# A change to a kernel

A Trainium2 kernel in raw Bass. Each change is traced through the code before it is run; then its result is given, and at the end why.

## The inputs

From the reference program:

~~~python
kernel_name = 'mk_xattn_seq_d2_seqx_r8_9a1179'
~~~

The reference program's inputs, by name, type and shape:

~~~text
x: float32 [4, 256, 256]
ctx_1024: float32 [4, 1601, 128]
mask_BxS2_bk0: bool [4, 1601]
L0_xattn_ln_q_g: float32 [256]
L0_xattn_ln_q_b: float32 [256]
L0_xattn_Wq: float32 [256, 1024]
L0_xattn_Wkv: float32 [128, 2048]
L0_xattn_Wo: float32 [1024, 256]
L0_xattn_attn_gate: float32 [1]
L0_xattn_ln_ff_g: float32 [256]
L0_xattn_ln_ff_b: float32 [256]
L0_xattn_W1: float32 [256, 1024]
L0_xattn_W2: float32 [1024, 256]
L0_xattn_ff_gate: float32 [1]
L1_xattn_W_mem: float32 [256, 128]
L1_xattn_W_gate: float32 [256, 512]
L1_xattn_b_gate: float32 [256]
L1_xattn_norm_w: float32 [256]
~~~

## The kernel

This version passes the check below. Parts that the changes do not touch are left out, as marked.

~~~python
import concourse.bass as bass
from concourse import mybir
from contextlib import ExitStack
F32 = mybir.dt.float32
F32R = mybir.dt.float32r
U8 = mybir.dt.uint8
ACT = mybir.ActivationFunctionType
ALU = mybir.AluOpType
AX = mybir.AxisListType
P = 128
BIG = 2.0 ** 100
RECIPROCAL_PARTS = 4
PAIRS = 8
KEY_GROUPS = 7
# ... lines 15 to 30 left out
def full_phase(j):
    units = range(4) if j % 2 == 0 else range(4, KEY_GROUPS)
# ... lines 33 to 52 left out
def cross_attention_kernel(nc, x, media, media_mask, ln_q_g, ln_q_b, Wq, Wkv, Wo, attn_gate,
                           ln_ff_g, ln_ff_b, W1, W2, ff_gate, W_mem, W_gate, b_gate, norm_w, out):
    BATCH, TOK, DIM = x.shape
    KEYS, MED = media.shape[1:]
# ... lines 57 to 59 left out
    QT = TOK // P
    DT = DIM // P
    FT = FF // P
    KT = -(-KEYS // P)
    TAIL = KEYS - (KT - 1) * P
    GROUPS = -(-KT // 2)
    KPAD = KEYS + KEYS % 2
# ... lines 67 to 73 left out
    TURN = 3
    TUNITS = -(-KT // TURN)
# ... lines 76 to 78 left out
    BODY = body_order()
    FIRST = first_order(BODY)
    LAST = [k for i in BODY if i[1] < AHEAD[i[0]] for k in [i] + items(LAST_EXTRAS.get(i, ""))]
# ... lines 82 to 85 left out
        for item in BODY:
# ... lines 87 to 98 left out
    def bank_of(order, item):
        return FIRST_BANKS.get(item, BANK[item]) if order is FIRST else BANK[item]
# ... lines 101 to 108 left out
        for item in order:
# ... lines 110 to 118 left out
    IN_LAST, _ = occupants(LAST, held)
    x_v = x.rearrange("b (t p) d -> b p t d", p=P)
    out_v = out.rearrange("b (t p) d -> b p t d", p=P)
    media_full = media[:, 0:(KT - 1) * P, :].rearrange("b (t p) e -> b p t e", p=P)
# ... lines 123 to 128 stand in the diff
            return ctx.enter_context(nc.sbuf_tensor(name, shape, dt))
        def ph(name, shape, dt=F32):
            return phase.enter_context(nc.sbuf_tensor(name, shape, dt))
        def sem(name):
            return ctx.enter_context(nc.semaphore(name))
        ident = sb("ident", [P, P])
# ... lines 135 to 146 left out
        mt_hi, mt_lo = ph("mt_hi", [MED, KPAD], F32R), ph("mt_lo", [MED, KPAD], F32R)
        mt = ph("mt", [MED, KEYS])
        wq = ph("wq", [P, DT, INNER])
        mask8 = ph("mask8", [P, BATCH, KEYS], U8)
        k_hi, k_lo = ph("k_hi", [P, 2, KPAD], F32R), ph("k_lo", [P, 2, KPAD], F32R)
        q_hi, q_lo = ph("q_hi", [P, PAIRS, TOK], F32R), ph("q_lo", [P, PAIRS, TOK], F32R)
        maskrow = ph("maskrow", [P, KPAD], F32R)
# ... lines 154 to 160 stand in the diff
        z = ph("z", [P, QT, DIM])
        zt = ph("zt", [P, DT, TOK])
        v = ph("v", [P, 2, KT, 2 * P])
        ring = ph("ring", [P, GROUPS, 2, 2, TOK])
        raw_kv = ring[:, 0:2, :, :, :].rearrange("p g h i q -> p (g h i q)")
        acc = ph("acc", [P, 2, 2, TOK])
# ... lines 167 to 184 left out
        nats = [nat0, nat1]
        def lanes(name, shape, dt=F32):
            return [ph(f"{name}{lane}", shape, dt) for lane in range(LANES)]
# ... lines 188 to 190 left out
        mts_hi, mts_lo = lanes("t_mt_hi", [MED, KPAD], F32R), lanes("t_mt_lo", [MED, KPAD], F32R)
        gms_hi, gms_lo = lanes("t_gm_hi", [MED, TOK], F32R), lanes("t_gm_lo", [MED, TOK], F32R)
        p1s = lanes("t_p1", [P, QT, KPAD])
        pts = lanes("t_pt", [P, KT, TOK])
        uts = lanes("t_u", [MED, TOK])
        cxs = lanes("t_cx", [P, QT, DIM])
        gxs = lanes("t_gx", [P, QT, DIM])
        gate_s = lanes("t_gate", [P, QT, DIM])
# ... lines 199 to 204 stand in the diff
        l1rec = lanes("t_rec", [P, QT])
        l1sum = lanes("t_sum", [P, QT])
        ctx.enter_context(phase)
        psum = ctx.enter_context(nc.psum_tensor("psum", [P, 4096], F32))
        score_set = [psum[:, 1024 * i:1024 * (i + 1)] for i in range(2)]
        aux = [psum[:, 512 * i:512 * (i + 1)] for i in range(4, 8)]
        aux_pair = [psum[:, 1024 * i:1024 * (i + 1)].rearrange("p (h n) -> p h n", h=2) for i in (2, 3)]
        lane_psum = [psum[:, 2048 * lane:2048 * (lane + 1)] for lane in range(LANES)]
        lane_bank = [[lane_psum[lane][:, 512 * i:512 * (i + 1)] for i in range(4)] for lane in range(LANES)]
        assert BANK["A", 6] == 0 and BANK["A", 7] == BANK["R", 7] == 3 and BANK["O", 0] == 2
        turn_psum = [score_set[1][:, 0:512], score_set[1][:, 512:1024], aux[0], aux[1]]
        gate_psum, wctx_psum = score_set[0], aux[0]
        first_hidden = psum[:, 2560:3584]
        ff2_psum = [aux[2], aux[3], aux[2], aux[3]]
# ... lines 219 to 225 stand in the diff
               "o_full": 1,
# ... lines 227 to 239 stand in the diff
        S.update({(n, lane): sem(f"s_{n}_{lane}") for n in LANE_NAMES for lane in range(LANES)})
        S.update({(n, part): sem(f"s_{n}_{part}") for n in ("wk_in", "wv_in", "wq_in") for part in range(2)})
        TAIL_STEPS = 3 * LANES
        ROUNDS = BATCH // LANES
        def need(eng, name, it, per, k):
            if it * per + k > 0:
                eng.wait_ge(S[name], it * per + k)
        def upto(eng, name, b, k):
            if b * PER[name] + k > 0:
                eng.wait_ge(S[name], b * PER[name] + k)
        def emptied(eng, b, item):
            kind, n = item[0], item[1]
            if kind == "K":
                upto(eng, "k_lo", b, n * NCH + item[2] + 1)
            elif kind == "V":
                upto(eng, "v_in", b, n * GROUPS + item[2] + 1)
            elif kind == "M":
# ... lines 257 to 262 stand in the diff
                upto(eng, "od_in", b, n + 1)
            elif kind == "W":
                upto(eng, "zt_in", b, n + 1)
            elif kind == "G":
                upto(eng, "q_lo", b, n + 1)
            elif kind == "O":
                upto(eng, "x1_ready", b, n + 1)
        def split_mm(dst, parts):
            for n, (a, m) in enumerate(parts):
                mm = nc.tensor.matmul(dst, a, m, start=(n == 0), stop=(n == len(parts) - 1))
# ... lines 273 to 275 left out
        def rows_of(t):
            return P if t < KT - 1 else TAIL
        def turned(u):
            return u * TURN * P, min((u + 1) * TURN * P, KEYS)
        block = ctx.enter_context(nc.Block())
        @block.sync
        def _(sp):
            sp.dma_start(mask8[:, 0, :], media_mask[0:1, :].broadcast_to([P, KEYS])).then_inc(S["mask0_in"], 16)
            sp.dma_start(nat0[:, 0:2 * TURN, :], media_full[0, :, 0:2 * TURN, :]).then_inc(S["media0_in"], 16)
            sp.dma_start(nat0[:, 2 * TURN:KT - 1, :], media_full[0, :, 2 * TURN:KT - 1, :]).then_inc(S["media_in"], 16)
            sp.dma_start(nat0[0:TAIL, KT - 1, :], media_tail[0, :, :]).then_inc(S["media_in"], 16)
            wq_v = Wq.rearrange("(t p) n -> p t n", p=P)
            for part, w in enumerate((slice(0, NEAR), slice(NEAR, INNER))):
                sp.dma_start(raw_kv[:, w], Wkv[:, w]).then_inc(S["wk_in", part], 16)
                sp.dma_start(wq[:, :, w], wq_v[:, :, w]).then_inc(S["wq_in", part], 16)
                sp.dma_start(raw_kv[:, INNER:2 * INNER][:, w], Wkv[:, INNER:2 * INNER][:, w]).then_inc(S["wv_in", part], 16)
            sp.dma_start(wo[:, :, :], Wo.rearrange("(t p) n -> p t n", p=P)).then_inc(S["weights_in"], 16)
            for i in range(1, BATCH):
                sp.dma_start(xs[:, i, :, :], x_v[i, :, :, :]).then_inc(S["x_in"], 16)
                sp.dma_start(mask8[:, i, :], media_mask[i:i + 1, :].broadcast_to([P, KEYS])).then_inc(S["x_in"], 16)
            for dst, src in (
                (gates[:, 0:1], attn_gate.rearrange("(a n) -> a n", a=1).broadcast_to([P, 1])),
# ... lines 298 to 308 stand in the diff
            for dst, src in (
                (raw_wg[:, :, :], W_gate.rearrange("(t p) n -> p t n", p=P)),
                (wm[:, :, :], W_mem.rearrange("(t p) n -> p t n", p=P)),
                (bgate[:, :], b_gate.rearrange("(a n) -> a n", a=1).broadcast_to([P, DIM])),
            ):
                sp.dma_start(dst, src).then_inc(S["gate_weights_in"], 16)
# ... lines 315 to 318 left out
            ):
                sp.dma_start(dst, src).then_inc(S["late_weights_in"], 16)
            def store(it):
                for lane in range(LANES):
                    for t in range(QT):
                        need(sp, ("out_ready", lane), it, QT, t + 1)
# ... lines 325 to 330 stand in the diff
                        .then_inc(S["media_in", lane], 16)
                    sp.dma_start(nats[lane][0:TAIL, KT - 1, :], media_tail[it * LANES + lane, :, :])\
                        .then_inc(S["media_in", lane], 16)
                if it:
                    store(it - 1)
            store(ROUNDS - 1)
            for lane in range(LANES):
                sp.wait_ge(S["out_stored", lane], 16 * QT * ROUNDS)
        @block.gpsimd
        def _(pool):
            nc.gpsimd.memset(ident[:, :], 0.0).then_inc(S["identity"], 1)
# ... lines 342 to 394 left out
        def _(act):
# ... lines 396 to 401 left out
            def gelu(i, half):
                act.wait_ge(S["ff_hidden"], 2 * i + half + 1)
                if half == 0 and i >= LANES:
                    act.wait_ge(S["ff_out"], i - LANES + 1)
# ... lines 406 to 408 left out
            def x2_turned(i):
                act.wait_ge(S["x2t_psum"], i + 1)
                nc.scalar.copy(zts[i][:, :, :], x2t_bank[i].rearrange("p (t q) -> p t q", t=DT))\
                    .then_inc(S["x2t_ready"], 1)
            def memory_hi(i):
                act.wait_ge(S["gm_psum"], i + 1)
                nc.scalar.activation(gms_hi[i % LANES][:, :], gm_bank[i][:, 0:TOK], ACT.Copy, scale=L1_SCALE)\
                    .then_inc(S["gm_hi_ready"], 1)
            def tanh(it, lane, tiles=range(QT)):
                for t in tiles:
                    need(act, ("ctx_ready", lane), it, QT, t + 1)
                    nc.scalar.activation(gate_s[lane][:, t, :], gate_s[lane][:, t, :],
                                         ACT.Tanh, scale=0.5).then_inc(S["gate_ready", lane], 1)
            def softmax(it, lane, t):
                need(act, ("l1_max", lane), it, QT, t + 1)
# ... lines 424 to 431 stand in the diff
                    nc.scalar.copy(pts[lane][0:r, 2 * u:2 * u + w, :],
                                   lane_bank[lane][u % 4][0:r, 0:w * TOK].rearrange("p (t q) -> p t q", t=w))\
                        .then_inc(S["pt_act", lane], 1)
            def u_in(it, lane, tiles=(0, 1)):
                c0, c1 = tiles[0] * P, (tiles[-1] + 1) * P
                need(act, ("u_psum", lane), it, QT, tiles[-1] + 1)
                nc.scalar.copy(uts[lane][:, c0:c1], lane_bank[lane][3][:, c0:c1]).then_inc(S["u_ready", lane], len(tiles))
            def finish(it, lane, tiles=range(QT)):
                for t in tiles:
                    need(act, ("fused_ready", lane), it, QT, t + 1)
                    nc.scalar.activation(squares[lane][:, t, :], fuseds[lane][:, t, :], ACT.Square,
# ... lines 443 to 450 stand in the diff
                    .then_inc(S["norms_in"], 16)
            def attention(b, order):
                if order is FIRST:
                    act.wait_ge(S["norms_psum"], 1)
                    nc.scalar.copy(norms[:, :, :], score_set[0][:, 0:4 * DT].rearrange("p (a t) -> p a t", a=4))\
                        .then_inc(S["norms_ready"], 1)
                    act.wait_ge(S["norms_ready"], 1)
                for item in order:
                    kind, n = item[0], item[1]
                    if kind in USES_BANK:
                        bank = aux[bank_of(order, item)]
                    if kind == "B":
# ... lines 463 to 469 stand in the diff
                        upto(act, "mt_mixed", b, NCH * n + item[2] + 1)
                        nc.scalar.copy(mt_hi[:, c0:c1], mt[:, c0:c1]).then_inc(S["mt_hi"], 1)
# ... lines 472 to 479 stand in the diff
                        r = (slice(32, 64), slice(96, 128))[item[2]]
                        nc.scalar.activation(maskrow[r, 0:KEYS], inv8[r, :], ACT.Copy, scale=-BIG)\
                            .then_inc(S["maskrow_ready"], 1)
                    elif kind == "W":
                        upto(act, "w_full", b, n + 1)
                        for t in range(DT):
                            last = nc.scalar.activation(zt[:, t, :], bank[:, t * TOK:(t + 1) * TOK], ACT.Identity,
                                                        scale=norms[:, 0, t:t + 1], bias=norms[:, 1, t:t + 1])
                        last.then_inc(S["zt_in"], 1)
                    elif kind == "G":
# ... lines 490 to 492 left out
                        nc.scalar.activation(q_hi[:, m:m + 2, :], bank.rearrange("p (a q) -> p a q", a=2),
                                             ACT.Copy, scale=qs[:, 0:1]).then_inc(S["q_hi"], 1)
                    elif kind == "K":
                        c0, c1 = CHUNKS[item[2]]
                        upto(act, "k_full", b, n * NCH + item[2] + 1)
                        nc.scalar.copy(k_hi[:, n % 2, c0:c1], bank[:, 0:c1 - c0]).then_inc(S["k_hi"], 1)
# ... lines 499 to 506 left out
                    elif kind == "R":
                        upto(act, "r_full", b, n + 1)
                        nc.scalar.copy(nm[:, :], bank[:, 0:TOK]).then_inc(S["nm_in"], 1)
                    elif kind == "D":
                        upto(act, "ad_full", b, n + 1)
                        upto(act, "ot_ready", b, n)
                        nc.scalar.copy(od[:, :], aux[BANK[("A", n)]]).then_inc(S["od_in"], 1)
# ... lines 514 to 543 left out
            turned_in(3)
            x2_turned(0)
# ... lines 546 to 583 stand in the diff
            nc.vector.memset(ones[:, :], 1.0)
            nc.vector.memset(maskrow[0:32, :].bitcast(F32), 1.0 / 32)
            nc.vector.memset(maskrow[64:96, :].bitcast(F32), 1.0 / 32)
            nc.vector.memset(negl[:, :, :, HD // 2:HD].bitcast(F32), 1.0 / 32)
            nc.vector.memset(mt_hi[:, KEYS:KPAD].bitcast(F32), 0.0)
            nc.vector.memset(mt_lo[:, KEYS:KPAD].bitcast(F32), 0.0).then_inc(S["consts"], 1)
            dve.wait_ge(S["identity"], 3)
            nc.vector.tensor_copy(identr[:, :], ident[:, :]).then_inc(S["consts"], 1)
# ... lines 592 to 611 left out
            def ff_sum(i):
                dve.wait_ge(S["ff_out"], i + 1)
                for t in range(QT):
                    last = nc.vector.scalar_tensor_tensor(xs[:, i, t, :], ff2_psum[i][:, t * DIM:(t + 1) * DIM],
                                                          gates[:, 1:2], xs[:, i, t, :], ALU.mult, ALU.add)
                last.then_inc(S["x2_ready"], 1)
            def memory_lo(i):
                dve.wait_ge(S["gm_hi_ready"], i + 1)
                nc.vector.scalar_tensor_tensor(gms_lo[i % LANES][:, :], gm_bank[i][:, 0:TOK], L1_SCALE,
                                               gms_hi[i % LANES][:, :].bitcast(F32), ALU.mult, ALU.subtract)\
                    .then_inc(S["gm_lo_ready"], 1)
# ... lines 623 to 631 stand in the diff
                    last = nc.vector.reduce_max(l1top[lane][:, half:half + 1], lane_psum[lane][:, c0:c1], axis=AX.X)
                tail_step(last)
                nc.vector.tensor_scalar(l1max[lane][:, t:t + 1], l1top[lane][:, 0:1], l1top[lane][:, 1:2], -1.0,
                                        ALU.max, ALU.mult).then_inc(S["l1_max", lane], 1)
            def probabilities_in(it, lane):
                for u in range(1, GROUPS, 2):
                    need(dve, ("pt_psum", lane), it, GROUPS, u + 1)
                    nc.vector.tensor_copy(pts[lane][:, 2 * u:2 * u + 2, :],
                                          lane_bank[lane][u % 4].rearrange("p (t q) -> p t q", t=2))\
                        .then_inc(S["pt_dve", lane], 1)
            def context(it, lane, tiles=range(QT)):
                need(dve, ("gx_ready", lane), it, 1, 1)
                for t in tiles:
                    need(dve, ("ctx_psum", lane), it, QT, t + 1)
                    bank = lane_bank[lane][2 + t]
                    nc.vector.tensor_scalar(cxs[lane][:, t, :], bank[:, 0:DIM], l1rec[lane][:, t:t + 1], None, ALU.mult)
                    nc.vector.scalar_tensor_tensor(gate_s[lane][:, t, :], bank[:, DIM:2 * DIM], l1rec[lane][:, t:t + 1],
                                                   gxs[lane][:, t, :], ALU.mult, ALU.add)\
                        .then_inc(S["ctx_ready", lane], 1)
            def gate_of_tokens(it, lane):
                if it == 0 and lane == 0:
                    dve.wait_ge(S["gate_weights_in"], 16 * 3)
                need(dve, ("l1_exp", lane), it, QT, QT)
                tail_step(nc.vector.reciprocal(l1rec[lane][:, :], l1den[lane][:, :]))
                need(dve, ("gx_psum", lane), it, 1, 1)
                nc.vector.tensor_tensor(gxs[lane][:, :, :], lane_bank[lane][1].rearrange("p (t d) -> p t d", t=QT),
                                        bgate[:, :].unsqueeze(1).broadcast_to([P, QT, DIM]), ALU.add)\
                    .then_inc(S["gx_ready", lane], 1)
            def fuse(it, lane, tiles=range(QT)):
                for t in tiles:
                    need(dve, ("gate_ready", lane), it, QT, t + 1)
                    tail_step(nc.vector.scalar_tensor_tensor(fuseds[lane][:, t, :], gate_s[lane][:, t, :], 1.0,
                                                             cxs[lane][:, t, :], ALU.add, ALU.mult))
                    nc.vector.scalar_tensor_tensor(fuseds[lane][:, t, :], fuseds[lane][:, t, :], 0.5,
                                                   xs[:, it * LANES + lane, t, :], ALU.mult, ALU.add)\
                        .then_inc(S["fused_ready", lane], 1)
            def mean_square(it, lane, tiles=range(QT)):
                for t in tiles:
                    need(dve, ("square_ready", lane), it, QT, t + 1)
                    nc.vector.tensor_scalar(var[:, lane, t:t + 1], l1sum[lane][:, t:t + 1], 1.0 / DIM, RMS_EPS,
                                            ALU.mult, ALU.add).then_inc(S["ssq_ready", lane], 1)
            def result(it, lane, tiles=range(QT)):
                need(dve, ("out_stored", lane), it, 16 * QT, 0)
                for t in tiles:
                    need(dve, ("rms_ready", lane), it, QT, t + 1)
                    nc.vector.scalar_tensor_tensor(ress[lane][:, t, :], fuseds[lane][:, t, :],
                                                   rstd[:, lane, t:t + 1], normw[:, :],
                                                   ALU.mult, ALU.mult).then_inc(S["out_ready", lane], 1)
            def attention(b, order):
# ... lines 681 to 685 left out
                for item in order:
# ... lines 687 to 715 left out
                    elif kind == "T":
                        c0, c1 = turned(item[2])
                        upto(dve, "t_full", b, n * TUNITS + item[2] + 1)
                        nc.vector.scalar_tensor_tensor(mt[:, c0:c1], mask8[:, b + 1, c0:c1], msum[:, 1:2],
                                                       bank[:, 0:c1 - c0], ALU.max, ALU.mult).then_inc(S["mt_in"], 1)
# ... lines 721 to 734 left out
                    elif kind == "Q":
# ... lines 736 to 738 left out
                        nc.vector.scalar_tensor_tensor(q_lo[:, m:m + 2, :], bank.rearrange("p (a q) -> p a q", a=2),
                                                       qs[:, 0:1], q_hi[:, m:m + 2, :].bitcast(F32),
                                                       ALU.mult, ALU.subtract).then_inc(S["q_lo"], 1)
# ... lines 742 to 767 left out
                    elif kind == "U":
# ... lines 769 to 773 left out
                        nc.vector.tensor_tensor(acc[0:TAIL, :, 0, :], acc[0:TAIL, :, 0, :],
                                                ring[0:TAIL, GROUPS - 1, :, 0, :], ALU.add).then_inc(S["acc_ready"], 1)
                    elif kind == "E":
# ... lines 777 to 779 left out
                        nc.vector.reciprocal(rec[:, i * w:(i + 1) * w], od[:, TOK + i * w:TOK + (i + 1) * w])\
                            .then_inc(S["rec_ready"], 1)
                    elif kind == "F":
# ... lines 783 to 785 left out
                        nc.vector.tensor_tensor(ot[:, n % PAIRS, :], od[:, 0:TOK], rec[:, :], ALU.mult)\
                            .then_inc(S["ot_ready"], 1)
                    elif kind == "H":
# ... lines 789 to 793 left out
                        last.then_inc(S["x1_ready"], 1)
# ... lines 795 to 806 left out
            dve.wait_ge(S["x1_ready"], BATCH)
            statistics(BATCH - 1)
            for lane in range(LANES):
                nc.vector.memset(mts_hi[lane][:, KEYS:KPAD].bitcast(F32), 0.0)
                nc.vector.memset(mts_lo[lane][:, KEYS:KPAD].bitcast(F32), 0.0).then_inc(S["pad_ready", lane], 1)
            normalised(BATCH - 1)
            dve.wait_ge(S["wctx_psum"], 1)
            nc.vector.tensor_copy(wctx[:, :], wctx_psum).then_inc(S["wctx_ready"], 1)
            ff_sum(0)
# ... lines 816 to 865 stand in the diff
            HEAD_ROWS = (slice(0, HD), slice(HD, P))
            pe.wait_ge(S["identity"], 3)
            def transpose_tokens(dst, src):
                for t in range(DT):
                    for q in range(QT):
                        last = nc.tensor.transpose(dst[:, t * TOK + q * P:t * TOK + (q + 1) * P],
# ... lines 872 to 890 left out
            def hidden(i, half):
                pe.wait_ge(S["ff_zt"], i + 1)
                if (i, half) == (0, 0):
                    pe.wait_ge(S["late_weights_in"], 16 * 3)
# ... lines 895 to 906 left out
            def ff_out(i):
                if i == 0:
                    pe.wait_ge(S["x1_ready"], BATCH)
                elif i >= 2:
                    pe.wait_ge(S["x2_ready"], i - 1)
                for t in range(QT):
                    for f in range(FT):
                        if t == 0 and f % 4 == 0:
                            pe.wait_ge(S["ff_gelu"], 2 * i + f // 4 + 1)
                        last = mm(ff2_psum[i][:, t * DIM:(t + 1) * DIM], gts[i % LANES][:, f, t * P:(t + 1) * P],
                                  w2[:, f, :], start=(f == 0), stop=(f == FT - 1))
                last.then_inc(S["ff_out"], 1)
            def turn_x2(i):
                pe.wait_ge(S["x2_ready"], i + 1)
                if i == 0:
                    pe.wait_ge(S["wctx_ready"], 1)
                elif i == 1:
                    pe.wait_ge(S["x2t_ready"], 1)
                transpose_tokens(x2t_bank[i], xs[:, i, :, :]).then_inc(S["x2t_psum"], 1)
            def turned_memory(i):
                pe.wait_ge(S["x2t_ready"], i + 1)
                if i == 0:
                    pe.wait_ge(S["ff_zt"], BATCH)
                elif i == 1:
                    pe.wait_ge(S["gm_lo_ready"], 1)
# ... lines 932 to 945 stand in the diff
                    pe.wait_ge(S["pad_ready", lane], 1)
                else:
                    need(pe, ("l1_exp", lane), it, QT, t)
                q = slice(t * P, (t + 1) * P)
                hi, lo = mts_hi[lane], mts_lo[lane]
                for n, c0 in enumerate(range(0, KPAD, 512)):
# ... lines 952 to 957 stand in the diff
                    if c1 in (1024, KPAD):
                        last.then_inc(S["l1_scores", lane], 1)
            def turn_probabilities(it, lane):
                need(pe, ("l1_exp", lane), it, QT, QT)
                for u in range(GROUPS):
# ... lines 963 to 966 left out
                    for i, t in enumerate(range(2 * u, min(2 * u + 2, KT))):
                        r = rows_of(t)
                        for q in range(QT):
                            c0 = i * TOK + q * P
                            last = nc.tensor.transpose(lane_bank[lane][u % 4][0:r, c0:c0 + P],
                                                       p1s[lane][:, q, t * P:t * P + r], ident[:, :])
                    last.then_inc(S["pt_psum", lane], 1)
            def weighted_media(it, lane, parts=((0, TOK),)):
                for c0, c1 in parts:
                    for t in range(KT):
                        r = rows_of(t)
                        last = mm(lane_bank[lane][3][:, c0:c1], nats[lane][0:r, t, :], pts[lane][0:r, t, c0:c1],
                                  start=(t == 0), stop=(t == KT - 1))
                    last.then_inc(S["u_psum", lane], (c1 - c0) // P)
            def combine_weights():
                pe.wait_ge(S["wg_ready"], 1)
                pe.wait_ge(S["ff_zt"], 3)
                for t in range(DT):
                    nc.tensor.transpose(wctx_psum[:, t * P:(t + 1) * P], wm[:, t, :], ident[:, :])
                for t in range(DT):
                    last = mm(wctx_psum[:, DIM:2 * DIM], wm[:, t, :], wg[:, DT + t, :], start=(t == 0), stop=(t == DT - 1))
                last.then_inc(S["wctx_psum"], 1)
            def context(it, lane, tiles=range(QT)):
                for q in tiles:
                    need(pe, ("u_ready", lane), it, QT, q + 1 if len(tiles) == 1 else QT)
                    mm(lane_bank[lane][2 + q], uts[lane][:, q * P:(q + 1) * P], wctx[:, :], start=True, stop=True)\
                        .then_inc(S["ctx_psum", lane], 1)
            def gate_of_tokens(it, lane):
                for q in range(QT):
                    for t in range(DT):
                        last = mm(lane_bank[lane][1][:, q * DIM:(q + 1) * DIM],
                                  zts[it * LANES + lane][:, t, q * P:(q + 1) * P], wg[:, t, :],
                                  start=(t == 0), stop=(t == DT - 1))
                last.then_inc(S["gx_psum", lane], 1)
            def attention(b, order):
# ... lines 1002 to 1006 left out
                for item in order:
# ... lines 1008 to 1083 left out
                    elif kind == "S":
# ... lines 1085 to 1095 left out
                        tiles = range(2 * g, min(2 * g + 2, KT))
# ... lines 1097 to 1154 left out
            turn_x2(0)
            ff_out(1)
            hidden(3, 0)
            turned_memory(0)
            turn_x2(1)
            hidden(3, 1)
# ... lines 1161 to 1214 stand in the diff
def kernel(**inputs):
    import numpy as _np
# ... lines 1217 to 1230 left out
~~~

## The check

Each version is built for the chip and then run in the instruction-level simulator with its race detector on. The run must end, and the outputs must be finite and agree with the reference within bounds. A version can fail by a data race, a semaphore race, a deadlock, NaN or inf, wrong values, a read of memory that it has not written, or a refusal by the build. The simulator fills memory that was never written with NaN and refuses most reads of bytes that still belong to an earlier tile. The race detector takes semaphore waits and drains, with what follows from them, as order. Queue order serves between TensorE's matmuls and transposes, except in the row-tile case below; on another engine it does not order a compute instruction's write after an earlier compute instruction's read, whatever the distance. It also counts as data races, when nothing orders them, two engines on one PSUM bank and 32-partition quadrant, reads included; two matmuls from different row tiles of one tiling mode into one bank and quadrant; and two Pool instructions in which different Q7 cores both read or both write the same 16 partitions, the cores being counted from each operand's start partition. A wait on an engine's compute instruction covers its earlier compute instructions. Most reads of SBUF or PSUM bytes last written under another tensor's name are refused, padding included.

## Change 1, to the kernel above

~~~diff
--- before.py
+++ after.py
@@ -123,6 +123,7 @@
     media_tail = media[:, (KT - 1) * P:KEYS, :]
     LANES = 2
     assert BATCH % LANES == 0
+    turned_media = nc.dram_tensor("turned_media", [BATCH, MED, KEYS], F32, kind="Internal").ap()
     with ExitStack() as ctx:
         phase = ExitStack()
         def sb(name, shape, dt=F32):
@@ -154,7 +155,8 @@
         inv8 = ph("inv8", [P, KEYS], U8)
         msum = ph("msum", [P, 6])
         part = ph("part", [P, TUNITS])
-        unread = ph("unread", [P, KEYS])
+        rawt = ph("rawt", [P, KEYS])
+        unread = ph("unread", [P, TURN * P])
         qs = ph("qs", [P, 1])
         normrows = ph("normrows", [4 * DT, P])
         identr = ph("identr", [P, P], F32R)
@@ -199,6 +201,7 @@
         fuseds = lanes("t_fused", [P, QT, DIM])
         squares = lanes("t_square", [P, QT, DIM])
         ress = lanes("t_res", [P, QT, DIM])
+        raws = lanes("t_raw", [MED, KEYS])
         l1top = lanes("t_top", [P, 2])
         l1max = lanes("t_max", [P, QT])
         l1den = lanes("t_den", [P, QT])
@@ -219,7 +222,6 @@
         x2t_bank = [aux[0], aux[0], lane_bank[0][0], lane_bank[1][0]]
         gm_bank = [aux[1], aux[1], lane_bank[0][0], lane_bank[1][0]]
         PIECES = [(0, 1024), (1024, 1536), (1536, KEYS)]
-        MEDIA_ORDER = [[(0, 0), (0, 1), (0, 2), (1, 0), (1, 1), (1, 2)], [(0, 0), (1, 0), (0, 1), (0, 2), (1, 1), (1, 2)]]
         PER = {"media_in": 32,
                "t_full": TUNITS, "w_full": 1, "g_full": PAIRS // 2, "k_full": NCH * PAIRS, "v_full": GROUPS * PAIRS // 2,
                "m_full": 2 * SCORE_STEPS * PAIRS, "r_full": PAIRS, "s_full": 2 * GROUPS * PAIRS, "ad_full": PAIRS,
@@ -227,13 +229,13 @@
                "k_hi": NCH * PAIRS, "v_in": GROUPS * PAIRS // 2, "q_hi": PAIRS // 2, "zt_in": 1, "nm_in": PAIRS,
                "p_ready": GROUPS * PAIRS, "od_in": PAIRS, "mt_hi": NCH, "part_in": TUNITS,
                "k_lo": NCH * PAIRS, "m_max": SCORE_STEPS * PAIRS, "m4_ready": PAIRS, "negl_ready": PAIRS,
-               "q_lo": PAIRS // 2, "mt_in": TUNITS, "rec_ready": RECIPROCAL_PARTS * PAIRS, "ot_ready": PAIRS,
+               "q_lo": PAIRS // 2, "mt_in": TUNITS, "raw_in": TUNITS, "raw_out": 16, "rec_ready": RECIPROCAL_PARTS * PAIRS, "ot_ready": PAIRS,
                "x1_ready": 1, "mt_mixed": NCH, "mt_lo": NCH, "inv_ready": 1, "qs_ready": 1, "var_ready": 1, "z_ready": 1,
                "maskrow_ready": 2, "attention_step": 6, "mask_summed": 1,
                "acc_done": (GROUPS - 2) * PAIRS, "acc_folded": PAIRS, "acc_ready": PAIRS, "rstd_ready": 1}
         NAMES = list(PER) + """norms_in norms_psum norms_ready weights_in consts identity kv_hi kv_split
             gates_ready gate_weights_in wg_psum wg_ready wctx_psum wctx_ready late_weights_in ff_var ff_rstd ff_z ff_turned ff_zt ff_hidden ff_gelu ff_out x2_ready x2t_psum x2t_ready gm_psum gm_hi_ready gm_lo_ready x0_in x_in mask0_in media0_in tail_step""".split()
-        LANE_NAMES = """media_in media_t_psum media_hi media_lo pad_ready
+        LANE_NAMES = """media_in raw_back media_hi media_lo pad_ready
             l1_scores l1_max l1_exp pt_psum pt_act pt_dve u_psum u_ready gx_psum gx_ready ctx_psum ctx_ready
             gate_ready fused_ready square_ready ssq_ready rms_ready out_ready out_stored""".split()
         S = {n: sem("s_" + n) for n in NAMES}
@@ -257,6 +259,7 @@
                 upto(eng, "m_max", b, n * SCORE_STEPS + item[2] + 1)
             elif kind == "T":
                 upto(eng, "mt_in", b, n * TUNITS + item[2] + 1)
+                upto(eng, "raw_in", b, n * TUNITS + item[2] + 1)
             elif kind == "R":
                 upto(eng, "nm_in", b, n + 1)
             elif kind == "A":
@@ -298,11 +301,16 @@
                 (gates[:, 1:2], ff_gate.rearrange("(a n) -> a n", a=1).broadcast_to([P, 1])),
             ):
                 sp.dma_start(dst, src).then_inc(S["weights_in"], 16)
+            def keep_turned(b):
+                upto(sp, "raw_in", b, TUNITS)
+                sp.dma_start(turned_media[b, :, :], rawt[:, :]).then_inc(S["raw_out"], 16)
             for b in range(BATCH - 1):
                 upto(sp, "t_full", b, TUNITS)
                 sp.dma_start(nat0[:, 0:KT - 1, :], media_full[b + 1, :, :, :]).then_inc(S["media_in"], 16)
                 sp.dma_start(nat0[0:TAIL, KT - 1, :], media_tail[b + 1, :, :]).then_inc(S["media_in"], 16)
+                keep_turned(b)
             upto(sp, "t_full", BATCH - 1, TUNITS)
+            keep_turned(BATCH - 1)
             upto(sp, "g_full", BATCH - 1, PAIRS // 2)
             upto(sp, "k_full", BATCH - 1, PAIRS * NCH)
             upto(sp, "v_full", BATCH - 1, PAIRS // 2 * GROUPS)
@@ -325,6 +333,12 @@
                         sp.dma_start(out_v[it * LANES + lane, :, t, :], ress[lane][:, t, :])\
                             .then_inc(S["out_stored", lane], 16)
             for it in range(ROUNDS):
+                for lane in range(LANES):
+                    if it == 0 and lane == 0:
+                        sp.wait_ge(S["raw_out"], 16 * BATCH)
+                        sp.wait_ge(S["x1_ready"], BATCH)
+                    need(sp, ("media_lo", lane), it, len(PIECES), 0)
+                    sp.dma_start(raws[lane][:, :], turned_media[it * LANES + lane, :, :]).then_inc(S["raw_back", lane], 16)
                 for lane in range(LANES):
                     need(sp, ("u_psum", lane), it, QT, 0)
                     sp.dma_start(nats[lane][:, 0:KT - 1, :], media_full[it * LANES + lane, :, :, :])\
@@ -424,8 +438,8 @@
                 nc.scalar.activation(p1s[lane][:, t, 0:KEYS], lane_psum[lane][:, 0:KEYS], ACT.Exp,
                                      bias=l1max[lane][:, t:t + 1],
                                      accum_out=l1den[lane][:, t:t + 1]).then_inc(S["l1_exp", lane], 1)
-            def probabilities_in(it, lane):
-                for u in range(0, GROUPS, 2):
+            def probabilities_in(it, lane, units=range(0, GROUPS, 2)):
+                for u in units:
                     need(act, ("pt_psum", lane), it, GROUPS, u + 1)
                     r = rows_of(2 * u)
                     w = 2 if 2 * u + 1 < KT else 1
@@ -443,8 +457,12 @@
                                          accum_out=l1sum[lane][:, t:t + 1]).then_inc(S["square_ready", lane], 1)
             def media_hi(it, lane, piece):
                 c0, c1 = PIECES[piece]
-                need(act, ("media_t_psum", lane), it, len(PIECES), piece + 1)
-                nc.scalar.copy(mts_hi[lane][:, c0:c1], lane_psum[lane][:, c0:c1]).then_inc(S["media_hi", lane], 1)
+                if piece == 0:
+                    need(act, ("raw_back", lane), it, 16, 16)
+                nc.scalar.copy(mts_hi[lane][:, c0:c1], raws[lane][:, c0:c1]).then_inc(S["media_hi", lane], 1)
+            def all_media_hi(i):
+                for piece in range(len(PIECES)):
+                    media_hi(*divmod(i, LANES), piece)
             act.dma_start(xs[:, 0, :, :], x_v[0, :, :, :]).then_inc(S["x0_in"], 16)
             for i, row in enumerate((ln_q_g, ln_q_b, ln_ff_g, ln_ff_b)):
                 act.dma_start(normrows[i * DT:(i + 1) * DT, :], row.rearrange("(t p) -> t p", p=P))\
@@ -463,7 +481,8 @@
                         if order is FIRST:
                             act.wait_ge(S["mask0_in"], 16)
                         upto(act, "qs_ready", b, n)
-                        nc.scalar.activation(unread[:, :], mask8[:, b + 1, :], ACT.Copy, accum_out=msum[:, 0:1])\
+                        upto(act, "raw_out", b, 16)
+                        nc.scalar.activation(rawt[:, :], mask8[:, b + 1, :], ACT.Copy, accum_out=msum[:, 0:1])\
                             .then_inc(S["mask_summed"], 1)
                     elif kind == "P":
                         c0, c1 = REAL_CHUNKS[item[2]]
@@ -472,8 +491,18 @@
                     elif kind == "T":
                         c0, c1 = turned(item[2])
                         upto(act, "mt_in", b, n * TUNITS + item[2] + 1)
-                        nc.scalar.activation(unread[:, c0:c1], mt[:, c0:c1], ACT.Copy,
+                        upto(act, "part_in", b, n * TUNITS + item[2])
+                        nc.scalar.activation(unread[:, 0:c1 - c0], mt[:, c0:c1], ACT.Copy,
                                              accum_out=part[:, item[2]:item[2] + 1]).then_inc(S["part_in"], 1)
+                        if item[2] == 0:
+                            upto(act, "mask_summed", b, n + 1)
+                        kept = [item]
+                        if order is FIRST:
+                            kept = [("T", n, u) for u in range(TUNITS) if u == item[2] - 1 or u == item[2] == TUNITS - 1]
+                        for _, _, u in kept:
+                            c0, c1 = turned(u)
+                            nc.scalar.copy(rawt[:, c0:c1], aux[bank_of(order, ("T", n, u))][:, 0:c1 - c0])\
+                                .then_inc(S["raw_in"], 1)
                     elif kind == "I":
                         upto(act, "inv_ready", b, n + 1)
                         upto(act, "s_full", b, n * PER["s_full"])
@@ -546,38 +575,38 @@
             gelu(3, 0)
             memory_hi(0)
             x2_turned(1)
+            all_media_hi(0)
             gelu(3, 1)
             memory_hi(1)
-            for it in range(ROUNDS):
-                if it:
-                    for lane in range(LANES):
-                        tanh(it - 1, lane)
-                for lane, piece in MEDIA_ORDER[it]:
-                    media_hi(it, lane, piece)
-                for t in range(QT):
-                    for lane in range(LANES):
-                        softmax(it, lane, t)
-                for lane in range(LANES):
+            all_media_hi(1)
+            for t in range(QT):
+                softmax(0, 0, t)
+            for i in range(1, BATCH):
+                it, lane = divmod(i, LANES)
+                before = divmod(i - 1, LANES)
+                probabilities_in(*before, (0, 2))
+                softmax(it, lane, 0)
+                probabilities_in(*before, (4, 6))
+                if i >= 2:
+                    finish(*divmod(i - 2, LANES))
+                if i < BATCH - 1:
+                    all_media_hi(i + 1)
+                softmax(it, lane, 1)
+                if i < BATCH - 1:
+                    x2_turned(i + 1)
+                u_in(*before)
+                if i < BATCH - 1:
+                    memory_hi(i + 1)
+                else:
                     probabilities_in(it, lane)
-                for lane in range(LANES):
-                    if it:
-                        finish(it - 1, lane)
-                if it < ROUNDS - 1:
-                    for lane in range(LANES):
-                        x2_turned(LANES * (it + 1) + lane)
-                        u_in(it, lane)
-                    for lane in range(LANES):
-                        memory_hi(LANES * (it + 1) + lane)
-            last = ROUNDS - 1
-            u_in(last, 0)
-            u_in(last, 1, (0,))
-            tanh(last, 0)
-            tanh(last, 1, (0,))
-            finish(last, 0)
-            u_in(last, 1, (1,))
-            finish(last, 1, (0,))
-            tanh(last, 1, (1,))
-            finish(last, 1, (1,))
+                tanh(*before)
+            finish(*divmod(BATCH - 2, LANES))
+            last = divmod(BATCH - 1, LANES)
+            for t in range(QT):
+                u_in(*last, (t,))
+            for t in range(QT):
+                tanh(*last, (t,))
+                finish(*last, (t,))
         @block.vector
         def _(dve):
             steps = [0, 0]
@@ -623,9 +652,12 @@
             def media_lo(it, lane, piece):
                 c0, c1 = PIECES[piece]
                 need(dve, ("media_hi", lane), it, len(PIECES), piece + 1)
-                nc.vector.tensor_tensor(mts_lo[lane][:, c0:c1], lane_psum[lane][:, c0:c1],
+                nc.vector.tensor_tensor(mts_lo[lane][:, c0:c1], raws[lane][:, c0:c1],
                                         mts_hi[lane][:, c0:c1].bitcast(F32), ALU.subtract)\
                     .then_inc(S["media_lo", lane], 1)
+            def all_media_lo(i):
+                for piece in range(len(PIECES)):
+                    media_lo(*divmod(i, LANES), piece)
             def maximum(it, lane, t):
                 for half, (c0, c1) in enumerate(((0, 1024), (1024, KEYS))):
                     need(dve, ("l1_scores", lane), it, 2 * QT, 2 * t + half + 1)
@@ -816,50 +848,44 @@
             ff_sum(1)
             memory_lo(0)
             memory_lo(1)
+            all_media_lo(0)
             ff_sum(2)
-            for it in range(ROUNDS):
-                for lane, piece in MEDIA_ORDER[it]:
-                    if it or (lane, piece) != (1, 2):
-                        media_lo(it, lane, piece)
-                    if it == 0 and (lane, piece) == (1, 0):
-                        ff_sum(3)
-                maximum(it, 0, 0)
-                if it == 0:
-                    media_lo(it, 1, 2)
-                maximum(it, 1, 0)
-                maximum(it, 0, 1)
-                maximum(it, 1, 1)
-                for lane in range(LANES):
+            all_media_lo(1)
+            maximum(0, 0, 0)
+            ff_sum(3)
+            maximum(0, 0, 1)
+            for i in range(1, BATCH):
+                it, lane = divmod(i, LANES)
+                before = divmod(i - 1, LANES)
+                maximum(it, lane, 0)
+                probabilities_in(*before)
+                gate_of_tokens(*before)
+                if i >= 2:
+                    fuse(*divmod(i - 2, LANES))
+                maximum(it, lane, 1)
+                if i >= 2:
+                    dve.wait_ge(S["late_weights_in"], 16 * 3)
+                    mean_square(*divmod(i - 2, LANES))
+                    result(*divmod(i - 2, LANES))
+                if i < BATCH - 1:
+                    all_media_lo(i + 1)
+                    memory_lo(i + 1)
+                else:
                     probabilities_in(it, lane)
-                if it:
-                    dve.wait_ge(S["late_weights_in"], 16 * 3)
-                    for lane in range(LANES):
-                        fuse(it - 1, lane)
-                    for lane in range(LANES):
-                        mean_square(it - 1, lane)
-                    for lane in range(LANES):
-                        result(it - 1, lane)
-                for lane in range(LANES):
-                    if it < ROUNDS - 1:
-                        memory_lo(LANES * (it + 1) + lane)
-                    gate_of_tokens(it, lane)
-                if it < ROUNDS - 1:
-                    for lane in range(LANES):
-                        context(it, lane)
-            last = ROUNDS - 1
-            context(last, 0)
-            context(last, 1, (0,))
-            fuse(last, 0)
-            fuse(last, 1, (0,))
-            mean_square(last, 0)
-            result(last, 0, (0,))
-            context(last, 1, (1,))
-            mean_square(last, 1, (0,))
-            result(last, 0, (1,))
-            fuse(last, 1, (1,))
-            result(last, 1, (0,))
-            mean_square(last, 1, (1,))
-            result(last, 1, (1,))
+                context(*before)
+            before, last = divmod(BATCH - 2, LANES), divmod(BATCH - 1, LANES)
+            gate_of_tokens(*last)
+            fuse(*before)
+            mean_square(*before)
+            result(*before)
+            context(*last, (0,))
+            context(*last, (1,))
+            fuse(*last, (0,))
+            mean_square(*last, (0,))
+            fuse(*last, (1,))
+            result(*last, (0,))
+            mean_square(*last, (1,))
+            result(*last, (1,))
         @block.tensor
         def _(pe):
             mm = nc.tensor.matmul
@@ -932,14 +958,6 @@
                 for t in range(DT):
                     last = mm(gm_bank[i][:, 0:TOK], wm[:, t, :], zts[i][:, t, :], start=(t == 0), stop=(t == DT - 1))
                 last.then_inc(S["gm_psum"], 1)
-            def turn_media(it, lane, t0, t1):
-                need(pe, ("media_in", lane), it, 32, 32)
-                for t in range(t0, t1):
-                    r = rows_of(t)
-                    last = nc.tensor.transpose(lane_psum[lane][:, t * P:t * P + r], nats[lane][0:r, t, :],
-                                               ident[0:r, 0:r])
-                    if t in (7, 11, KT - 1):
-                        last.then_inc(S["media_t_psum", lane], 1)
             def scores(it, lane, t):
                 if t == 0:
                     pe.wait_ge(S["gm_lo_ready"], it * LANES + lane + 1)
@@ -952,6 +970,10 @@
                     c1 = min(c0 + 512, KPAD)
                     if t == 0 and n != 1:
                         need(pe, ("media_lo", lane), it, len(PIECES), max(n, 1))
+                    if t == 0 and it and n == 0:
+                        need(pe, ("gx_ready", lane), it, 1, 0)
+                    if t == 0 and it and n >= 2:
+                        need(pe, ("ctx_ready", lane), it - 1, QT, n - 1)
                     last = split_mm(lane_psum[lane][:, c0:c1], [(gms_hi[lane][:, q], hi[:, c0:c1]),
                                                                 (gms_hi[lane][:, q], lo[:, c0:c1]),
                                                                 (gms_lo[lane][:, q], hi[:, c0:c1])])
@@ -1161,54 +1183,37 @@
             turned_memory(1)
             ff_out(2)
             pe.wait_ge(S["ff_gelu"], 2 * BATCH)
-            turn_media(0, 0, 0, KT)
+            scores(0, 0, 0)
+            ff_out(3)
+            scores(0, 0, 1)
             pe.wait_ge(S["x2t_ready"], 2)
-            pe.wait_ge(S["gm_lo_ready"], 2)
-            turn_media(0, 1, 0, 8)
-            ff_out(3)
-            pe.wait_ge(S["x2_ready"], 3)
-            turn_media(0, 1, 8, KT - 1)
-            for it in range(ROUNDS):
-                scores(it, 0, 0)
-                if it == 0:
-                    pe.wait_ge(S["x2_ready"], BATCH)
-                    turn_media(0, 1, KT - 1, KT)
-                scores(it, 1, 0)
-                scores(it, 0, 1)
-                scores(it, 1, 1)
-                for lane in range(LANES):
+            pe.wait_ge(S["x2_ready"], BATCH)
+            for i in range(1, BATCH):
+                it, lane = divmod(i, LANES)
+                before = divmod(i - 1, LANES)
+                scores(it, lane, 0)
+                turn_probabilities(*before)
+                need(pe, ("pt_dve", before[1]), before[0], GROUPS // 2, GROUPS // 2)
+                gate_of_tokens(*before)
+                scores(it, lane, 1)
+                need(pe, ("pt_act", before[1]), before[0], GROUPS // 2 + 1, GROUPS // 2 + 1)
+                need(pe, ("media_in", before[1]), before[0], 32, 32)
+                if i < BATCH - 1:
+                    turn_x2(i + 1)
+                weighted_media(*before)
+                if i < BATCH - 1:
+                    turned_memory(i + 1)
+                else:
                     turn_probabilities(it, lane)
-                if it == ROUNDS - 1:
-                    for lane in range(LANES):
-                        need(pe, ("pt_dve", lane), it, GROUPS // 2, GROUPS // 2)
-                        gate_of_tokens(it, lane)
-                for lane in range(LANES):
-                    need(pe, ("pt_act", lane), it, GROUPS // 2 + 1, GROUPS // 2 + 1)
-                    need(pe, ("pt_dve", lane), it, GROUPS // 2, GROUPS // 2)
-                    if it < ROUNDS - 1:
-                        turn_x2(LANES * (it + 1) + lane)
-                        weighted_media(it, lane)
-                if it < ROUNDS - 1:
-                    for lane in range(LANES):
-                        turned_memory(LANES * (it + 1) + lane)
-                        gate_of_tokens(it, lane)
-                    for lane in range(LANES):
-                        context(it, lane)
-                else:
-                    weighted_media(it, 0)
-                    weighted_media(it, 1, ((0, P),))
-                    context(it, 0)
-                    context(it, 1, (0,))
-                    weighted_media(it, 1, ((P, TOK),))
-                    context(it, 1, (1,))
-                if it < ROUNDS - 1:
-                    for lane in range(LANES):
-                        pe.wait_ge(S["gm_lo_ready"], LANES * (it + 1) + lane + 1)
-                        need(pe, ("gx_ready", lane), it, 1, 1)
-                        turn_media(it + 1, lane, 0, 8)
-                    for lane in range(LANES):
-                        need(pe, ("ctx_ready", lane), it, QT, QT)
-                        turn_media(it + 1, lane, 8, KT)
+                context(*before)
+            last = divmod(BATCH - 1, LANES)
+            need(pe, ("pt_dve", last[1]), last[0], GROUPS // 2, GROUPS // 2)
+            gate_of_tokens(*last)
+            need(pe, ("pt_act", last[1]), last[0], GROUPS // 2 + 1, GROUPS // 2 + 1)
+            need(pe, ("media_in", last[1]), last[0], 32, 32)
+            weighted_media(*last, ((0, P), (P, TOK)))
+            context(*last, (0,))
+            context(*last, (1,))
 _INS = ['x', 'ctx_1024', 'mask_BxS2_bk0', 'L0_xattn_ln_q_g', 'L0_xattn_ln_q_b', 'L0_xattn_Wq', 'L0_xattn_Wkv',
         'L0_xattn_Wo', 'L0_xattn_attn_gate', 'L0_xattn_ln_ff_g', 'L0_xattn_ln_ff_b', 'L0_xattn_W1', 'L0_xattn_W2',
         'L0_xattn_ff_gate', 'L1_xattn_W_mem', 'L1_xattn_W_gate', 'L1_xattn_b_gate', 'L1_xattn_norm_w']
~~~

### Trace

1. Hunks in order.
- DRAM `turned_media` [BATCH, MED, KEYS] added.
- `rawt` [P, KEYS] added, `unread` shrinks to [P, 384].
- Lane tiles `raws` [MED, KEYS] added in the second phase.
- `MEDIA_ORDER` removed; semaphores `raw_in` (TUNITS per batch), `raw_out` (16), lane `raw_back` replacing `media_t_psum`.
- `emptied` for T also waits on `raw_in`.
- SP: `keep_turned` stores `rawt`; tail loads `raws[lane]`.
- ACT: `media_hi` reads `raws`; B dumps into `rawt`; T copies its bank into `rawt`; tail reordered.
- DVE: `media_lo` reads `raws`; tail reordered.
- PE: `turn_media` removed with the waits around it; `scores` gains `gx_ready`, `ctx_ready` waits; tail reordered.

2. Numbers. GROUPS = 7 and u=6 has w=1, so KT = 13, TUNITS = 5. `x2t_bank` has four entries: BATCH = 4, ROUNDS = 2. QT = 2. Banks: lane 0 holds 0-3, lane 1 holds 4-7 (= aux[0..3]). `ff2_psum` = banks 6, 7, 6, 7; `x2t_bank` = 4, 4, 0, 4; `gm_bank` = 5, 5, 0, 4. With KPAD above 1536, `scores` covers all four banks of its lane.

3. T-bank copy. ACT reads the bank after `upto(act, "mt_in", ...)`, so after DVE's read of the same unit. PE refills it after `raw_in`. In FIRST, unit k copies the bank of k-1 (and unit 4 copies 3 and 4): five increments. Does ACT's read of bank u=k-1 collide with DVE's read of unit k, or does PE wait on `raw_in` k while ACT waits on `mt_in` k+1? DVE's unit k precedes through `mt_in`; a deadlock needs T k and k-1 on one bank in FIRST. `FIRST_BANKS` is left out, so this cannot be settled.

4. `rawt`. B for batch b+1 (n=1): `raw_out` ≥ 16b+16, the store of batch b, which SP issues after `raw_in` ≥ 5b+5. T unit 0 waits `mask_summed` ≥ b+n+1, covering B's write. SP's wait for b=0 is 5, met by FIRST's n=0 units; b=3 needs 20, met in attention(2). Each store needs a B that waited on the previous one, so one DMA is in flight per `raw_out` step. Batch 0's copies with n=0 wait `mask_summed` ≥ 1; the n=0 mask item is in omitted lines. `unread` reuse is held by `part_in`.

5. `raws` load. `raw_out` ≥ 64 orders the DRAM read; `x1_ready` ≥ 4 orders the write after the attention phase's use of those bytes. it=1: `media_lo` ≥ 3 covers DVE's reads and, through `media_hi`, ACT's. One DMA per lane semaphore at a time. ACT waits 16, then 32. All KEYS columns are written before the read. Growth is 2 × about 6.25 KiB; the total cannot be formed.

6. `mts_hi[0]` rewrite, `all_media_hi(2)` at ACT i=1: it follows `probabilities_in(0,0)`, which waited `pt_psum` from PE, later than `scores(0,0,1)`. Closed. `mts_lo` follows via `media_hi`. First writes at it=0 follow `x1_ready` ≥ 4 through `raw_back`.

7. `scores(0,0,0)` into banks 0-3 follows `ff_gelu` ≥ 8, which covers ACT's earlier reads there; `scores(0,0,1)` waits `l1_exp` 1. `ff_out(3)` (bank 7) waits `x2_ready` ≥ 2.

8. i=1, `scores(0,1,0)` into banks 4-7: `x2t_ready` 2 (bank 4), `gm_lo_ready` 2 (bank 5), `x2_ready` 4 (banks 6, 7). `turn_probabilities(0,0)` waits `l1_exp` 2; its reuse waits are omitted. `gate_of_tokens(0,0)` writes bank 1 after `pt_dve` 3; ACT reads banks 0, 2, 0, 2 only. `turn_x2(2)` writes bank 0 after `pt_act` 4. `weighted_media` writes bank 3 after `pt_dve`. `turned_memory(2)` waits `x2t_ready` 3. `context(0,0)` writes banks 2, 3 after `u_ready` 2.

9. Bank sharing by readers, i=1. Bank 0: ACT `memory_hi(2)`, then DVE `memory_lo(2)` by `gm_hi_ready`. Bank 1: DVE only. Banks 2, 3: DVE `context` after `ctx_psum`, which follows `u_in`. No two engines meet unordered.

10. i=2, `scores(1,0,0)`: bank 0 by `gm_lo_ready` 3; bank 1: `need(gx_ready, it=1, 1, 0)` = 1, placed before n=0, good; n=2 waits `ctx_ready` 1, n=3 waits 2. i=3 mirrors it on lane 1, `gm_lo_ready` 4.

11. `gms_hi[0]` rewrite by `memory_hi(2)`: `gm_psum` 3 comes after `scores(0,0,1)` on PE. `pts[0]` rewrite at i=3: `pt_psum` from PE after `weighted_media(0,0)`. `p1s[0]` rewrite by `softmax(1,0,0)`: `l1_max` follows `scores(1,0,0)`, after the transposes. `l1den[0]` rewrite: the scores waited `gx_ready` 1, after DVE's reciprocal. `uts[0]`: `u_psum` comes after `context(0,0)`. `nats` reload waits `u_psum` 2.

12. DVE-internal and ACT buffers. `l1rec[0]` rewritten by `gate_of_tokens(1,0)` at i=3; last read by `context(0,0)` on DVE. Its wait `l1_exp` 4 follows scores that waited `ctx_ready` 2. Closed; likewise `gxs[0]`. `cxs[0]`, `gate_s[0]` rewritten by `context(1,0)` (end of i=3), read by `fuse(0,0)` at i=2 on DVE. Is that write-after-read ordered? `result(0,0)` waited `rms_ready`, which by name follows `ssq_ready`, `square_ready`, `fused_ready`; the Pool lines are omitted. `mean_square` itself waits `square_ready`, which follows `fused_ready` for each t. Closed by that wait. `fuseds[0]` rewrite by `fuse(1,0)`: `result(1,0)` waits `out_stored` only afterwards; the reader `result(0,0)` is on DVE. `tail_step` waits inside `maximum` at i=3 come after `result(0,0)` and cover earlier DVE instructions, if it waits as its name suggests (body omitted). For lane 1, `result(0,1)` is followed by `tail_step` in `gate_of_tokens(1,1)`. `squares`/`l1sum[0]` rewrite follows `fused_ready`, after `mean_square(0,0)` on DVE.

13. Deadlock walk. i=1: PE scores(0,1,0) needs `media_lo` lane 1 and `x2_ready` 4; DVE gives both, needing `scores(0,0,0)`, `ff_out(3)` and ACT's `media_hi` lane 1. PE's `scores(0,0,1)` needs softmax(0,0,0), from maximum(0,0,0). ACT: probabilities (0,2), softmax(0,1,0), (4,6): DVE maximum(0,1,0) precedes its probabilities. `all_media_hi(2)` needs `raw_back` 32. SP order: raws it=0, nats it=0, raws it=1 lane 0 (`media_lo` 3, done), lane 1, nats it=1 (`u_psum`), store(0). No block. DVE `all_media_lo(2)`, `memory_lo(2)`, `context(0,0)` each have producers earlier. i=2: ACT `finish(0,0)` needs `fuse(0,0)`, after DVE `gate_of_tokens(0,1)`, needing PE `gx_psum`, needing `pt_dve`, needing transposes whose reuse needs ACT (4,6) at most, issued before `finish`. `result` depends on Pool, whose order is omitted and unchanged; ssq now arrives lane 0 t0, t1, lane 1 t0, t1. The old last round already emitted and consumed in that order, and `result(last,(0,))` precedes `mean_square(last,(1,))` in both. i=3: `turn_probabilities(1,1)` precedes `context(1,0)` on PE; its drains on ACT and DVE come before `tanh`/`context`; `u_in(1,0)` precedes them and needs only `weighted_media(1,0)`. `result(1,0)` needs store(0), issued after nats it=1. Progress holds.

14. Weighing. No printed line shows an unordered access, ambiguous wait or cycle. Open items rest on omitted lines: FIRST banks, space, Pool order. The riskiest new access is ACT's read of the T bank, closed by `upto(act, "mt_in", ...)` and `upto(eng, "raw_in", ...)`. The forecast is a pass.

Verdict before the run: it passes the check (chance of passing: 66 in 100).

### Result

The version failed with a data race.

~~~text
PsumBankConflict: PSUM bank conflict (core 0): Activation READ(psum) and the earlier PE WRITE(psum) both use PSUM bank 7, partitions 0-31, and nothing orders them: the earlier instruction is PE instruction #6469 and engine Activation is only synchronized with PE instructions through #6459.
Prior Instruction I-12094 :  PE Matmult out=[dt.float32@psum_set+3712:[[4096, 128], [1, 128]]] in=[dt.float32@t_pt1_set+2432:[[3328, 128], [1, 128]], dt.float32@nat1_set+1152:[[1664, 128], [1, 128]]] start_tensor_calc=False stop_tensor_calc=False tile_size=(128, 128) tile_position=(0, 0) 
Current Instruction I-2118 : ACT TensorCopy wait:S[s_u_psum_1]>=3 out=[dt.float32@t_u1_set:[[256, 128], [1, 128]]] in=[dt.float32@psum_set+3584:[[4096, 128], [1, 128]]]  update:S[s_u_ready_1]++1
~~~

## Trying a fix

Activation's read is `u_in(*last, (0,))`: offset 3584 is the start of bank 7, lane 1's `lane_bank[1][3]`, and `s_u_psum_1` >= 3 is it * QT + 1. PE's write is at 3712 = 3584 + 128, the second part; its operands name t = 9. `weighted_media(*last, ((0, P), (P, TOK)))` issues 13 matmuls per part. The first part raises `u_psum` to 3 at #6459; the second follows at once, and #6469 is its tenth. ACT may thus read columns 0:128 while PE writes 128:256 of the same bank. The old tail put `context(it, 1, (0,))`, with its `u_ready` wait, between the parts; the change merged them. The repair tried here holds the second part until `u_ready` reaches 3, and moving the existing `context` call back between them does so. The looped calls use one part and are safe.

~~~diff
--- before.py
+++ after.py
@@ -1212,6 +1212,7 @@
             need(pe, ("pt_act", last[1]), last[0], GROUPS // 2 + 1, GROUPS // 2 + 1)
             need(pe, ("media_in", last[1]), last[0], 32, 32)
-            weighted_media(*last, ((0, P), (P, TOK)))
+            weighted_media(*last, ((0, P),))
             context(*last, (0,))
+            weighted_media(*last, ((P, TOK),))
             context(*last, (1,))
 _INS = ['x', 'ctx_1024', 'mask_BxS2_bk0', 'L0_xattn_ln_q_g', 'L0_xattn_ln_q_b', 'L0_xattn_Wq', 'L0_xattn_Wkv',
~~~

`context(*last, (0,))` waits `u_ready` >= 3, which ACT raises after its read of bank 7, so the second part starts later. That context writes bank 6, not 7, and `context(*last, (1,))` still waits `u_ready` 4. Counts stay the same. ACT's first `u_in` needs only the first part, so no cycle appears. The remaining risk is a later conflict or a semaphore race in the tail, which the early stop may have hidden. Chance of passing: 88 in 100.

The patched version passed the check.

The run confirms that putting `context(*last, (0,))` between the halves clears the race, and it shows no second fault behind it; the patched version was not run on a chip. This is a cure: PE now waits for ACT's read. It gives up the overlap of that read with the second half, which the original did not have either, and keeps the rest of the change. The printed code shows no other split call.

## Why change 1 failed

The rule stands in the Trainium skill, "PSUM — Partial Sum Buffer": two engines that touch one bank and quadrant at once collide, even at disjoint columns. A chip would raise `PSUM_COLLISION` when the two overlap, and the reader can get wrong data.

The trace in hindsight. No step traced PSUM in the lines after the loops. Step 1 filed them under "tail reordered" and never listed the wait lost between the two halves.

Step 9, "Bank sharing by readers, i=1 … No two engines meet unordered", tested only the unsplit call, where `u_psum` rises by 2 after the last matmul. Step 10 extended the check to `scores` alone, and step 13 checked progress only. None of them carried the check to the last, split call.

The lines that decide were printed: `last.then_inc(S["u_psum", lane], (c1 - c0) // P)` sits inside the `parts` loop, and `u_in` waits for `tiles[-1] + 1`, so a single tile is released after half of the matmuls.

Step 14's "No printed line shows an unordered access" is therefore false, and it named the wrong access as riskiest.

Step 4's "n=0" units for batch 0 rest on no printed line: B and DVE's T read `mask8[:, b + 1, ...]`, and B waits on `mask0_in` in FIRST, which makes b = -1 and n = 1 likely there. The wait values come out the same, and this has no part in the failure.

To carry over. When an engine writes a PSUM bank again after a semaphore increment that releases a reader on another engine, check whether that read can overlap the later writes in the same quadrant, since disjoint columns do not separate them. Trace the lines after a rewritten loop as well, listing each wait that used to stand between the split calls.
